# A change to a kernel

A Trainium2 kernel in raw Bass. Each change is traced through the code before it is run; then its result is given, and at the end why.

## The inputs

The reference program's inputs, by name, type and shape:

~~~text
L0_attn_x: float32 [4, 256, 256]
L0_attn_w_qkv: float32 [256, 768]
L0_attn_q_scale: float32 [16]
L0_attn_k_scale: float32 [16]
L0_attn_norm1_w: float32 [256]
L0_attn_norm2_w: float32 [256]
L0_attn_gg_w1: float32 [256, 64]
L0_attn_gg_w2: float32 [64, 1]
L0_attn_w_o: float32 [256, 256]
L0_attn_mem_w1: float32 [256, 1024]
L0_attn_mem_w2: float32 [1024, 256]
L0_attn_ffn_w1: float32 [256, 682]
L0_attn_ffn_w3: float32 [256, 682]
L0_attn_ffn_w2: float32 [682, 256]
L0_ffn_W_up: float32 [256, 256]
L0_ffn_W_down: float32 [256, 256]
L0_ffn_W_gate: float32 [8, 256]
L0_ffn_W_expert: float32 [256, 256]
L1_attn_W_DKV_w: float32 [64, 256]
L1_attn_W_DKV_b: float32 [64]
L1_attn_W_UK_w: float32 [2048, 64]
L1_attn_W_UK_b: float32 [2048]
L1_attn_W_UV_w: float32 [2048, 64]
L1_attn_W_UV_b: float32 [2048]
L1_attn_W_KR_w: float32 [64, 128]
L1_attn_W_KR_b: float32 [64]
L1_attn_W_DQ_w: float32 [192, 256]
L1_attn_W_DQ_b: float32 [192]
L1_attn_W_UQ_w: float32 [2048, 192]
L1_attn_W_UQ_b: float32 [2048]
L1_attn_W_QR_w: float32 [64, 128]
L1_attn_W_QR_b: float32 [64]
L1_attn_W_O_w: float32 [256, 2048]
L1_attn_W_O_b: float32 [256]
L1_ffn_gate_w: float32 [16, 256]
L1_ffn_w1: float32 [16, 352, 256]
L1_ffn_w2: float32 [16, 256, 176]
L1_ffn_shared_w1: float32 [704, 256]
L1_ffn_shared_w2: float32 [256, 352]
~~~

## The kernel

This version passes the check below. Parts that the changes do not touch are left out, as marked.

~~~python
from contextlib import ExitStack
import numpy as np
import concourse.bass as bass
from concourse import mybir
F32 = mybir.dt.float32
R32 = mybir.dt.float32r
BF16 = mybir.dt.bfloat16
I32 = mybir.dt.int32
ALU = mybir.AluOpType
ACT = mybir.ActivationFunctionType
AX_X = mybir.AxisListType.X
T = 1024
NT = T // 128
SLOT = 832
NRAW = 3
NPART = 4
NMORE = 3
LAG = 5
NEG = -1.0e30
SM_OFF = {}
_at = 0
for _name, _n in (("ident", 128), ("cos", 32), ("sin", 32), ("qs", 16), ("ks", 16), ("dk", 2), ("dq", 2),
# ... lines 23 to 25 left out
SM_N = _at
CHUNKS = [("qkv0", 832, True), ("qkv1", 832, True)]
CHUNKS += [(f"fuse{h}", 642, False) for h in range(16)]
CHUNKS += [("wo", 512, True)]
CHUNKS += [(f"mem{j}", 512, True) for j in range(8)]
CHUNKS += [(f"ffn{j}", 768, True) for j in range(6)]
CHUNKS += [("up", 512, True), ("exp", 528, True), ("down", 512, True)]
CHUNKS += [("proj", 768, True)]
CHUNKS += [("gate", 32, True)]
CHUNKS += [(f"moe{j}", 768, True) for j in range(25)]
CH_OFF = {}
_at = 0
for _name, _n, _ in CHUNKS:
    CH_OFF[_name] = _at
    _at += _n
W_N = _at
class Engine:
    def __init__(self, sem):
        self.sem, self.count, self.todo, self.seen = sem, 0, [], {}
    def wait(self, *tokens):
        for sem, value in tokens:
            if self.seen.get(id(sem), 0) < value:
                self.seen[id(sem)] = value
                self.todo.append(lambda e, s=sem, v=value: e.wait_ge(s, v))
    def op(self, f, *tokens, signal=True):
        self.wait(*tokens)
        if signal:
            self.count += 1
            self.todo.append(lambda e: f(e).then_inc(self.sem, 1))
            return (self.sem, self.count)
        self.todo.append(f)
        return None
    def dma(self, out, in_, sem, value, *tokens):
        self.wait(*tokens)
        self.todo.append(lambda e: e.dma_start(out, in_).then_inc(sem, 16))
        return (sem, value)
    def play(self, e):
        for f in self.todo:
            f(e)
class Slot:
    def __init__(self, *parts):
        self.parts, self.free = parts, ()
class Ring:
    def __init__(self, slots):
        self.slots, self.at = slots, 0
    def take(self):
        s = self.slots[self.at % len(self.slots)]
        self.at += 1
        assert s.free is not None
        free, s.free = s.free, None
        return s, free
def build(nc, x, w, sm, sel, out):
    outer = ExitStack()
    with outer:
        def sb(name, shape, dt=F32, ctx=outer):
            return ctx.enter_context(nc.sbuf_tensor(name, shape, dt))
        def semaphore(name):
            return outer.enter_context(nc.semaphore(name))
        banks = [outer.enter_context(nc.psum_tensor(f"ps{i}", [128, 512], F32)) for i in range(8)]
        bank_free = [()] * 8
        def bank_ring(ids):
            r = Ring([Slot(banks[i]) for i in ids])
            for s, i in zip(r.slots, ids):
                s.free = bank_free[i]
            return r
        def ring_done(r, ids):
            for s, i in zip(r.slots, ids):
                bank_free[i] = s.free
        pe = Engine(semaphore("s_pe"))
        dve = Engine(semaphore("s_dve"))
        act = Engine(semaphore("s_act"))
        pool = Engine(semaphore("s_pool"))
        sp = Engine(semaphore("s_sp"))
        XO = sb("XO", [128, NT, 256])
        X1 = sb("X1", [128, NT, 256])
        NB = sb("NB", [128, NT, 256])
        AO = sb("AO", [128, NT, 256])
        AT = (sb("ATh", [128, 2, T], R32), sb("ATl", [128, 2, T], R32))
        BT = (sb("BTh", [128, 2, T], R32), sb("BTl", [128, 2, T], R32))
        SM = sb("SM", [128, SM_OFF["mask0"][0]])
        sm_ = lambda n: SM[:, SM_OFF[n][0]:SM_OFF[n][1]]
        ident = sm_("ident")
        raws = [(sb(f"wr{i}", [128, SLOT]), semaphore(f"s_w{i}")) for i in range(NRAW)]
        parts = [(sb(f"wh{i}", [128, SLOT], R32), sb(f"wl{i}", [128, SLOT], R32)) for i in range(NPART)]
        NTW = (sb("NTh", [128, 8, 256], R32), sb("NTl", [128, 8, 256], R32))
        MTW = (sb("MTh", [128, 2, 1024], R32), sb("MTl", [128, 2, 1024], R32))
        RTW = (sb("RTh", [128, 2, 16], R32), sb("RTl", [128, 2, 16], R32))
        bout = sb("bout", [128, 256])
        negh = sb("negh", [128, 128])
        st = sb("st", [128, NT, 6])
        mv = sb("mv", [128, NT, 2])
        ve = sb("ve", [128, NT])
        rs = sb("rs", [128, NT])
        r2 = sb("r2", [128, NT])
        v2 = sb("v2", [128, NT])
        s_in = semaphore("s_in")
        s_sm = semaphore("s_sm")
        s_out = semaphore("s_out")
        xv = x.rearrange("(t p) d -> p t d", p=128)
        s_x2 = semaphore("s_x2")
        n_early = SM_OFF["mask0"][0]
        t_x = [sp.dma(XO[:, 0:4, :], xv[:, 0:4, :], s_in, 16)]
        t_sm = sp.dma(SM[:, 0:n_early], sm[:, 0:n_early], s_sm, 16)
        index = {n: i for i, (n, _, _) in enumerate(CHUNKS)}
        loaded, raw_read, split_done, slot_of = {}, {}, {}, {}
        slots = [[b, (), len(CHUNKS)] for b in parts]
        def more_slots(bufs, last, token):
            slots.extend([b, token, index[last]] for b in bufs)
            pump()
        nxt = {"load": 0, "split": 0}
        def pump():
            going = True
            while going:
                going = False
                i = nxt["load"]
                if i < len(CHUNKS) and (i < NRAW or i - NRAW in raw_read):
                    name, n, _ = CHUNKS[i]
                    buf, sem = raws[i % NRAW]
                    free = (raw_read[i - NRAW],) if i >= NRAW else ()
                    loaded[i] = sp.dma(buf[:, 0:n], w[:, CH_OFF[name]:CH_OFF[name] + n], sem, 16 * (i // NRAW + 1), *free)
                    nxt["load"] += 1
                    going = True
                i = nxt["split"]
                while i < len(CHUNKS) and not CHUNKS[i][2]:
                    i += 1
                nxt["split"] = i
                if i < len(CHUNKS) and i in loaded:
                    open_ = [q for q in slots if q[1] is not None and i <= q[2]]
                    if open_:
                        slot = min(open_, key=lambda q: (q[2], q[3] if len(q) > 3 else 0))
                        n = CHUNKS[i][1]
                        raw, (hi, lo) = raws[i % NRAW][0], slot[0]
                        free, slot[1] = slot[1], None
                        slot_of[i] = slot
                        t = pool.op(lambda e, raw=raw, hi=hi, n=n: e.tensor_scalar(
                            hi[:, 0:n], raw[:, 0:n], 1.0, 0.0, ALU.mult, ALU.add), loaded[i], *free)
                        t = pool.op(lambda e, raw=raw, hi=hi, lo=lo, n=n: e.tensor_tensor(
                            lo[:, 0:n], raw[:, 0:n], hi[:, 0:n].bitcast(F32), ALU.subtract), t)
                        split_done[i] = raw_read[i] = t
                        nxt["split"] += 1
                        going = True
        def chunk(name):
            i = index[name]
            if CHUNKS[i][2]:
                hi, lo = slot_of[i][0]
                return hi, lo, split_done[i]
            return raws[i % NRAW][0], None, loaded[i]
        def chunk_done(name, token):
            i = index[name]
            if CHUNKS[i][2]:
                slot_of[i][1:] = [(token,), slot_of[i][2], i]
            else:
                raw_read[i] = token
            pump()
        t_negh = pool.op(lambda e: e.memset(negh[:, :], -0.5))
        pump()
        t_x.append(sp.dma(XO[:, 4:8, :], xv[:, 4:8, :], s_x2, 16))
        s_mk = semaphore("s_mk")
        masks = AO[:, :, :].rearrange("p t d -> p (t d)")[:, 0:896]
        t_mk = sp.dma(masks, sm[:, n_early:], s_mk, 16)
        def mm3(o, terms, *tokens, first=True, last=True, skip=False, signal=True):
            n = len(terms)
            pe.wait(*tokens)
            t = None
            for i, ((lh, ll), (rh, rl)) in enumerate(terms):
                for c, (a, b) in enumerate(((lh, rh), (lh, rl), (ll, rh))):
                    fin = i == n - 1 and c == 2
                    t = pe.op(lambda e, a=a, b=b, s=(first and i == 0 and c == 0), p=(last and fin):
                              e.matmul(o, a, b, start=s, stop=p, skip_group_check=skip), signal=fin and signal)
            return t
        def split_from(hi, lo, src, *tokens, scale=None):
            if scale is None:
                a = act.op(lambda e: e.copy(hi, src), *tokens)
                return dve.op(lambda e: e.tensor_tensor(lo, src, hi.bitcast(F32), ALU.subtract), a)
            a = act.op(lambda e: e.activation(hi, src, ACT.Copy, scale=scale), *tokens)
            return dve.op(lambda e: e.scalar_tensor_tensor(out=lo, in0=src, scalar=scale, in1=hi.bitcast(F32),
                                                           op0=ALU.mult, op1=ALU.subtract), a)
        def turn(src, dst, ring, half, ready, free=(), scale=None):
            done = []
            for k in range(2):
                s, fr = ring.take()
                b = s.parts[0]
                for c in range(4):
                    t = pe.op(lambda e, c=c, k=k, b=b: e.transpose(b[:, c * 128:(c + 1) * 128],
                              src[:, half * 4 + c, k * 128:(k + 1) * 128], ident), ready[c], t_sm, *fr,
                              signal=c == 3)
                sl = slice(half * 512, half * 512 + 512)
                t = split_from(dst[0][:, k, sl], dst[1][:, k, sl], b[:, :], t, *free,
                               scale=None if scale is None else scale[:, k:k + 1])
                s.free = (t,)
                done.append(t)
            return done[-1]
        def tilemean(src, half, ready, tiles=(0, 1, 2, 3)):
            for c in tiles:
                t = half * 4 + c
                a = dve.op(lambda e, t=t: e.bn_stats(st[:, t, :], src[:, t, :]), ready[c], signal=True)
                a = dve.op(lambda e, t=t: e.bn_aggr(mv[:, t, :], st[:, t, :]), a)
            return a
        def rsqrt_small(o, i, *tokens):
            n = i.shape[-1]
            return pool.op(lambda e: e.tensor_tensor(o, i, negh[:, 0:n], ALU.pow), t_negh, *tokens)
        def rsqrt_newton(y, v, hx, tmp, *tokens):
            dve.op(lambda e: e.tensor_scalar(hx, v, -0.5, None, ALU.mult), *tokens)
            d = dve.op(lambda e: e.tensor_scalar(y.bitcast(I32), v.bitcast(I32), -0.5, 1597463007.0, ALU.mult, ALU.add))
            for _ in range(3):
                d = dve.op(lambda e: e.tensor_tensor(tmp, y, y, ALU.mult), d)
                d = dve.op(lambda e: e.tensor_tensor(tmp, tmp, hx, ALU.mult), d)
                d = dve.op(lambda e: e.scalar_tensor_tensor(out=y, in0=tmp, scalar=1.5, in1=y, op0=ALU.add,
                                                            op1=ALU.mult), d)
            return d
        def layernorm(src, dst, half, ready, free=(), tiles=(0, 1, 2, 3)):
            return layernorm_apply(src, dst, half, layernorm_rstd(half, tilemean(src, half, ready, tiles)), free)
        def layernorm_rstd(half, a):
            hs = slice(half * 4, half * 4 + 4)
            a = dve.op(lambda e: e.tensor_scalar(ve[:, hs], mv[:, hs, 1], 1e-5, None, ALU.add), a)
            return rsqrt_small(rs[:, hs], ve[:, hs], a)
        def layernorm_apply(src, dst, half, p, free=()):
            out_ = []
            for c in range(4):
                t = half * 4 + c
                out_.append(dve.op(lambda e, t=t: e.tensor_scalar(dst[:, t, :], src[:, t, :], mv[:, t, 0:1],
                                   rs[:, t:t + 1], ALU.subtract, ALU.mult), p, *free))
            return out_
        l0 = ExitStack()
        VK = sb("VK", [128, NT, 16 * 33], ctx=l0)
        QKT = sb("QKT", [128, 4, T], ctx=l0)
        KB = [sb("KB0", [128, 8, 256], ctx=l0)]
        identb = sb("identb", [128, 128], BF16, ctx=l0)
        mb0 = sb("mb0", [128, 512], BF16, ctx=l0)
        mb1 = sb("mb1", [128, 384], BF16, ctx=l0)
        mx = sb("mx", [128, 6, 4], ctx=l0)
        rc = sb("rc", [128, 4, 8], ctx=l0)
        rg = sb("rg", [128, 4, 8], ctx=l0)
        lq = ExitStack()
        QKf = [sb(f"QKf{i}", [128, 512], ctx=lq) for i in range(4)]
        QSf = [sb(f"QSf{i}", [128, 512], ctx=lq) for i in range(4)]
        QRf = [sb(f"QRf{i}", [128, 512], ctx=lq) for i in range(2)]
        sso = sb("sso", [128, NT * 32], ctx=lq)
        rq = sb("rq", [128, NT * 32], ctx=lq)
        hx = sb("hx", [128, 64], ctx=lq)
        ntmp = sb("ntmp", [128, 64], ctx=lq)
        CT = sb("CT", [128, 2, 2, 16], ctx=lq)
        ST = sb("ST", [128, 2, 2, 16], ctx=lq)
        gth = sb("gth", [128, 2, 64], ctx=lq)
        gsl = sb("gsl", [128, 2, 64], ctx=lq)
        gj = sb("gj", [128, 64], ctx=lq)
        gz = sb("gz", [128, NT], ctx=lq)
        gt = sb("gt", [128, NT], ctx=lq)
        gq = sb("gq", [128, NT], ctx=lq)
        cosv = sm_("cos").rearrange("p (t d) -> p t d", t=2)
        sinv = sm_("sin").rearrange("p (t d) -> p t d", t=2)
        for s_, f_, nm in ((0, 0.25, "qs"), (1, 1.0, "ks")):
            sc = sm_(nm)
            full = sc.unsqueeze(1).to_broadcast([128, 2, 16])
            lowb = sc[:, 0:8].unsqueeze(1).to_broadcast([128, 2, 8])
            highb = sc[:, 8:16].unsqueeze(1).to_broadcast([128, 2, 8])
            dve.op(lambda e, s_=s_, f_=f_, full=full: e.scalar_tensor_tensor(
                out=CT[:, :, s_, :], in0=cosv, scalar=f_, in1=full, op0=ALU.mult, op1=ALU.mult), t_sm)
            dve.op(lambda e, s_=s_, f_=f_, highb=highb: e.scalar_tensor_tensor(
                out=ST[:, :, s_, 0:8], in0=sinv[:, :, 0:8], scalar=f_, in1=highb, op0=ALU.mult, op1=ALU.mult))
            t_tab = dve.op(lambda e, s_=s_, f_=f_, lowb=lowb: e.scalar_tensor_tensor(
                out=ST[:, :, s_, 8:16], in0=sinv[:, :, 8:16], scalar=f_, in1=lowb, op0=ALU.mult, op1=ALU.mult))
        vk4 = VK[:, :, :].rearrange("p t (h e) -> p t h e", h=16)
        t_ones = pool.op(lambda e: e.memset(vk4[:, :, :, 32:33], 1.0))
        f_m0, f_m1, f_n, f_b = bank_ring((0,)), bank_ring((1,)), bank_ring((2,)), bank_ring((3,))
        sbias, fb = f_b.take()
        def fuse(h):
            raw, _, tw = chunk(f"fuse{h}")
            uq, uk, uv, wo_ = raw[:, 0:256], raw[:, 256:321], raw[:, 321:385], raw[:, 386:642]
            buv = raw[:, 385:386]
            if h % 4 == 0:
                fuse.m = [f_m0.take(), f_m1.take()]
            if h % 4 == 0:
                fuse.tok = []
            for k in range(2):
                s, fr = fuse.m[k]
                p = pe.op(lambda e, s=s, k=k, h=h: e.matmul(s.parts[0][:, (h % 4) * 65:(h % 4) * 65 + 65],
                          uq[:, k * 128:(k + 1) * 128], uk, start=True, stop=True), tw, *fr)
            if h % 2 == 0:
                fuse.n = f_n.take()
            s, fr = fuse.n
            lo_ = 64 * (h % 2)
            pn = pe.op(lambda e, s=s, lo_=lo_: e.matmul(s.parts[0][lo_:lo_ + 64, 0:256], uv, wo_, start=True, stop=True), *fr)
            pb = pe.op(lambda e, h=h: e.matmul(sbias.parts[0][:, 0:256], buv.to_broadcast([128, 128]), wo_, start=h == 0,
                                               stop=h == 15), *fb)
            chunk_done(f"fuse{h}", pb)
            if h % 2 == 1:
                j = h // 2
                t = split_from(NTW[0][:, j, :], NTW[1][:, j, :], s.parts[0][:, 0:256], pn)
                s.free = (t,)
            if h % 4 == 3:
                j = h // 4
                for k in range(2):
                    s, fr = fuse.m[k]
                    v = s.parts[0][:, 0:260].rearrange("p (h c) -> p h c", c=65)
                    mh_, ml_ = (m[:, k, j * 256:j * 256 + 256].rearrange("p (h c) -> p h c", c=64) for m in MTW)
                    t = split_from(mh_, ml_, v[:, :, 0:64], p)
                    t = split_from(RTW[0][:, k, 4 * j:4 * j + 4], RTW[1][:, k, 4 * j:4 * j + 4], v[:, :, 64], t)
                    s.free = (t,)
                fuse.done = t
            if h == 15:
                fuse.bias = dve.op(lambda e: e.tensor_tensor(bout[:, :], sbias.parts[0][:, 0:256], sm_("bo"), ALU.add), pb)
                sbias.free = (fuse.bias,)
                for r, ids in ((f_m0, (0,)), (f_m1, (1,)), (f_n, (2,)), (f_b, (3,))):
                    ring_done(r, ids)
        ring4 = bank_ring((4, 5, 6, 7))
        t_h = [None, None]
        xn, rd0 = {}, {}
        def first_norm(half):
            hs = slice(half * 4, half * 4 + 4)
            xn[half] = layernorm(XO, X1, half, [t_x[half]] * 4)
            a = dve.op(lambda e, hs=hs: e.tensor_tensor(v2[:, hs], rs[:, hs], rs[:, hs], ALU.mult))
            a = dve.op(lambda e, hs=hs: e.tensor_tensor(v2[:, hs], v2[:, hs], mv[:, hs, 1], ALU.mult), a)
            a = dve.op(lambda e, hs=hs: e.tensor_scalar(v2[:, hs], v2[:, hs], 1e-6, None, ALU.add), a)
            p = rsqrt_small(r2[:, hs], v2[:, hs], a)
            rd0[half] = [dve.op(lambda e, t=t: e.tensor_scalar(NB[:, t, :], X1[:, t, :], r2[:, t:t + 1], None, ALU.mult), p,
                                xn[half][t % 4]) for t in range(half * 4, half * 4 + 4)]
        def first_turn(half):
            t_h[half] = turn(NB, AT, ring4, half, rd0[half], scale=sm_("nw")[:, 0:2])
        qkf = Ring([Slot(b) for b in QKf])
        qsf = Ring([Slot(b) for b in QSf])
        qrf = Ring([Slot(b) for b in QRf])
        w0h, w0l, t_w0 = chunk("qkv0")
        w1h, w1l, t_w1 = chunk("qkv1")
        t_vk, t_qkt, t_rope = [None] * NT, [None] * NT, [None] * NT
        t_gz, t_v, held, t_sq = [None] * NT, [None] * NT, {}, [None] * NT
        def project(t):
            tt = t % 2
            ts_ = slice(t * 128, (t + 1) * 128)
            sa, fa = ring4.take()
            ba = sa.parts[0]
            xs = [(AT[0][:, k, ts_], AT[1][:, k, ts_]) for k in range(2)]
            pa = mm3(ba[:, :], [(xs[0], (w0h[:, 0:512], w0l[:, 0:512])), (xs[1], (w1h[:, 0:512], w1l[:, 0:512]))],
                     t_h[t // 4], t_w0, t_w1, *fa)
            sv, fv = ring4.take()
            bv = sv.parts[0]
            project.last = mm3(bv[:, 0:320], [(xs[0], (w0h[:, 512:832], w0l[:, 512:832])),
                                              (xs[1], (w1h[:, 512:832], w1l[:, 512:832]))], *fv)
            s1, f1 = qkf.take()
            s2, f2 = qsf.take()
            QK, QS = s1.parts[0], s2.parts[0]
            a1 = act.op(lambda e: e.activation(QS[:, :], ba[:, :], ACT.Square), pa, *f2)
            a2 = act.op(lambda e: e.copy(QK[:, :], ba[:, :]), *f1)
            sa.free = (a2,)
            t_v[t] = act.op(lambda e: e.copy(vk4[:, t, :, 0:16], bv[:, 0:256].rearrange("p (h d) -> p h d", h=16)),
                            project.last)
            a4 = act.op(lambda e: e.activation(gth[:, tt, :], bv[:, 256:320], ACT.Tanh, scale=0.5),
                        *([t_gz[t - 2]] if t >= 2 else []))
            t_sq[t] = dve.op(lambda e: e.tensor_reduce(sso[:, t * 32:t * 32 + 32], QS[:, :].rearrange("p (h d) -> p h d", d=16),
                                                       AX_X, ALU.add), a1)
            d = dve.op(lambda e: e.scalar_tensor_tensor(out=gsl[:, tt, :], in0=gth[:, tt, :], scalar=1.0,
                       in1=bv[:, 256:320], op0=ALU.add, op1=ALU.mult), a4)
            sv.free = (d,)
            t_gz[t] = dve.op(lambda e: e.tensor_tensor_reduce(gj[:, :], gsl[:, tt, :], sm_("ggw2"), 0.5, 0.0,
                             ALU.mult, ALU.add, gz[:, t:t + 1]), d, *([t_gz[t - 1]] if t else []))
            held[t] = (s1, s2, a2)
        def head_norms(b):
            cs = slice(b * 64, b * 64 + 64)
            d = dve.op(lambda e: e.tensor_scalar(sso[:, cs], sso[:, cs], 1.0 / 16, 1e-6, ALU.mult, ALU.add), t_sq[2 * b + 1])
            t_rope[2 * b] = t_rope[2 * b + 1] = rsqrt_newton(rq[:, cs], sso[:, cs], hx[:, :], ntmp[:, :], d)
            ag = act.op(lambda e: e.activation(gt[:, 2 * b:2 * b + 2], gz[:, 2 * b:2 * b + 2], ACT.Tanh, scale=0.5),
                        t_gz[2 * b + 1])
            held[("g", b)] = dve.op(lambda e: e.scalar_tensor_tensor(out=gq[:, 2 * b:2 * b + 2], in0=gt[:, 2 * b:2 * b + 2],
                                    scalar=1.0, in1=sm_("dk"), op0=ALU.add, op1=ALU.mult), ag)
        def rotate(t):
            tt = t % 2
            s1, s2, a2 = held[t]
            s3, f3 = qrf.take()
            QK, QS, QR = s1.parts[0], s2.parts[0], s3.parts[0]
            d = dve.op(lambda e: e.tensor_tensor(
                QK[:, :].rearrange("p (h d) -> p h d", d=16), QK[:, :].rearrange("p (h d) -> p h d", d=16),
                rq[:, t * 32:t * 32 + 32].unsqueeze(2).to_broadcast([128, 32, 16]), ALU.mult), a2, t_rope[t])
            q4 = QK[:, :].rearrange("p (s h d) -> p s h d", s=2, d=16)
            o4 = QS[:, :].rearrange("p (s h d) -> p s h d", s=2, d=16)
            r4 = QR[:, :].rearrange("p (s h d) -> p s h d", s=2, d=16)
            for lo_ in (0, 8):
                for s_ in range(2):
                    pq = pool.op(lambda e, lo_=lo_, s_=s_: e.tensor_tensor(
                        o4[:, s_, :, lo_:lo_ + 8], q4[:, s_, :, 8 - lo_:16 - lo_],
                        ST[:, tt, s_, lo_:lo_ + 8].unsqueeze(1).to_broadcast([128, 16, 8]), ALU.mult), d, t_tab)
            for s_ in range(2):
                dc = dve.op(lambda e, s_=s_: e.tensor_tensor(
                    r4[:, s_], q4[:, s_], CT[:, tt, s_, :].unsqueeze(1).to_broadcast([128, 16, 16]), ALU.mult), d, *f3)
            held[t] = (s1, s2, s3, dc, pq)
        def rotated(t):
            tt = t % 2
            s1, s2, s3, dc, pq = held[t]
            QS, QR = s2.parts[0], s3.parts[0]
            dr = dve.op(lambda e: e.tensor_tensor(QR[:, :], QR[:, :], QS[:, :], ALU.add), dc, pq)
            s1.free = (dc, pq)
            s2.free = (dr,)
            t_vk[t] = dve.op(lambda e: e.tensor_scalar(
                vk4[:, t, :, 16:32], QR[:, 256:512].rearrange("p (h d) -> p h d", d=16),
                gq[:, t:t + 1], None, ALU.mult), dr, held[("g", t // 2)])
            held[t] = (s3, dr)
        def turned_qk(t):
            s3, dr = held[t]
            QR = s3.parts[0]
            bs, fr = ring4.take()
            b = bs.parts[0]
            for c in range(4):
                p = pe.op(lambda e, c=c: e.transpose(b[:, c * 128:(c + 1) * 128], QR[:, c * 128:(c + 1) * 128], ident),
                          dr, *fr, signal=c == 3)
            t_qkt[t] = act.op(lambda e: e.copy(QKT[:, :, t * 128:(t + 1) * 128],
                                               b[:, :].rearrange("p (c n) -> p c n", c=4)), p)
            bs.free = (t_qkt[t],)
            s3.free = (p, t_vk[t])
        first_norm(0)
        fuse(0)
        fuse(1)
        first_turn(0)
        first_norm(1)
        nf = 2
        kbr = Ring([Slot(KB[0])])
        kb_now = {}
        def make_kb(b, g):
            s, fr = kbr.take()
            for h in range(8):
                eng = dve if h % 2 else pool
                tk = eng.op(lambda e, h=h, s=s: e.tensor_scalar(
                    s.parts[0][:, h, :], QKT[:, 2 + g, b * 256:(b + 1) * 256], sm_("mh")[:, h:h + 1], 0.0,
                    ALU.mult, ALU.add), t_qkt[2 * b], t_qkt[2 * b + 1], *fr)
                if h == 6:
                    tp = tk
            kb_now[(b, g)] = (s, (tp, tk))
        for b in range(5):
            for t in (2 * b, 2 * b + 1):
                if b < 4:
                    project(t)
                    for _ in range(2):
                        if nf < 16:
                            fuse(nf)
                            nf += 1
# ... lines 459 to 465 left out
            if b == 3:
                chunk_done("qkv0", project.last)
                chunk_done("qkv1", project.last)
            if b < 4:
                head_norms(b)
                rotate(2 * b)
                rotate(2 * b + 1)
            if b == 3:
                make_kb(0, 0)
                t_cb = act.op(lambda e: e.copy(identb[:, :], ident), t_sm)
                t_cb = act.op(lambda e: e.copy(mb0[:, :], masks[:, 0:512]), t_mk)
                t_cb = act.op(lambda e: e.copy(mb1[:, :], masks[:, 512:896]))
        ring_done(ring4, (4, 5, 6, 7))
        lq_end = (last_of(pe), last_of(act), last_of(dve), last_of(pool))
        lq.close()
        KB.append(sb("KB1", [128, 8, 256], ctx=l0))
        P0 = [sb(f"P0{i}", [128, 4, 128], ctx=l0) for i in range(2)]
        P1 = [sb(f"P1{i}", [128, 2, 256], ctx=l0) for i in range(3)]
        SS = [sb(f"SS{i}", [128, 512], ctx=l0) for i in range(2)]
        PT = [sb(f"PT{i}", [128, 512], ctx=l0) for i in range(3)]
        for b in P1:
            t_p1z = pool.op(lambda e, b=b: e.memset(b[:, :, 0:64], 0.0), *lq_end)
        rS, rT, rO, rM = bank_ring((0, 1, 2)), bank_ring((3, 4)), bank_ring((5, 6)), bank_ring((7,))
        pr0 = Ring([Slot(b) for b in P0])
# ... lines 490 to 506 left out
        def scores(u):
# ... lines 508 to 510 left out
            bk = s.parts[0]
            n = 512 if qt == 0 else 384
            cols = slice(0, 128) if qt == 0 else slice(64, 256)
            pe.op(lambda e: e.matmul(bk[:, 0:n], QKT[:, g, b * 256 + qt * 128:b * 256 + qt * 128 + 128],
                                     kb.parts[0][:, h0:h0 + nh, cols], start=True, stop=False), *tk, *fr, signal=False)
            p = pe.op(lambda e: e.matmul(bk[:, 0:n], identb[:, :], (mb0 if qt == 0 else mb1)[:, :], start=False,
                                         stop=True), t_cb)
            if h0 + nh == 8 and qt == 1:
                kb.free = (p,)
            sm1, fm = mxr.take()
# ... lines 521 to 524 left out
            d2 = dve.op(lambda e: e.tensor_tensor(s2.parts[0][:, 0:n].rearrange("p (h k) -> p h k", h=nh), v,
                                                  m[:, 0:nh].unsqueeze(2).to_broadcast([128, nh, n // nh]),
                                                  ALU.subtract), d1, *f2)
            s.free = (d2,)
            sm1.free = (d2,)
            s3, f3 = (pr0 if qt == 0 else pr1).take()
            dst = s3.parts[0][:, :, :] if qt == 0 else s3.parts[0][:, :, 64:256]
            a = act.op(lambda e: e.activation(dst, s2.parts[0][:, 0:n].rearrange("p (h k) -> p h k", h=nh), ACT.Exp),
                       d2, *f3)
            s2.free = (a,)
            return s3, a
        def turns(u, s3, a):
# ... lines 537 to 544 left out
            s4, f4 = ptr.take()
            a = act.op(lambda e: e.copy(s4.parts[0][:, :], bk[:, :]), p, *f4)
            s.free = (a,)
            return s4, a
        obank = {}
        def weigh(u, s4, a):
# ... lines 551 to 556 left out
            for i in range(nh):
                h = h0 + i
                o = bk[:, h * 33:(h + 1) * 33]
                H = 8 * g + h
                if qt == 0:
                    p = pe.op(lambda e, o=o, i=i, H=H: e.matmul(o, s4.parts[0][:, i * 128:(i + 1) * 128], vk4[:, t, H, :],
                              start=True, stop=True), a, t_v[t], t_ones, t_vk[t], *fo, signal=i == nh - 1)
                else:
                    for k in range(2):
                        p = pe.op(lambda e, o=o, i=i, k=k, H=H: e.matmul(
                            o, s4.parts[0][:, (2 * i + k) * 128:(2 * i + k + 1) * 128], vk4[:, t - 1 + k, H, :],
                            start=k == 0, stop=k == 1), a, t_v[t], t_ones, t_vk[t], *fo,
                            signal=i == nh - 1 and k == 1)
            s4.free = (p,)
            if h0 + nh < 8:
# ... lines 572 to 574 left out
            c1, c2 = sr.parts
            d = dve.op(lambda e: e.reciprocal(c1, o3[:, :, 32]), p, *fr)
            d1 = dve.op(lambda e: e.tensor_scalar(c2, c1, sm_("dq")[:, qt:qt + 1], None, ALU.mult), d)
            hd = slice(g * 128, g * 128 + 128)
            d2 = dve.op(lambda e: e.tensor_tensor(AO[:, t, hd].rearrange("p (h d) -> p h d", d=16), o3[:, :, 0:16],
                                                  c1.unsqueeze(2).to_broadcast([128, 8, 16]), ALU.mult))
            d3 = dve.op(lambda e: e.tensor_tensor(NB[:, t, hd].rearrange("p (h d) -> p h d", d=16), o3[:, :, 16:32],
                                                  c2.unsqueeze(2).to_broadcast([128, 8, 16]), ALU.mult), d1, t_h[1])
            so.free = (d3,)
            sr.free = (d3,)
# ... lines 585 to 587 left out
        def o_project(t, ring):
            hi, lo, tw = chunk("wo")
            s, fr = ring.take()
            b = s.parts[0]
            ts_ = slice(t * 128, (t + 1) * 128)
            p = mm3(b[:, 0:256], [((BT[0][:, k, ts_], BT[1][:, k, ts_]), (hi[:, k * 256:k * 256 + 256], lo[:, k * 256:k * 256 + 256]))
                                  for k in range(2)], tw, t_at[t // 4], *fr)
            t_ow[t] = act.op(lambda e: e.copy(AO[:, t, :], b[:, 0:256]), p)
            s.free = (t_ow[t],)
            if t == NT - 1:
                chunk_done("wo", p)
        def turn_qm(half, ring):
            t_qm[half] = turn(NB, AT, ring, half, t_ao[half * 4:half * 4 + 4])
        def turn_at(half, ring):
            t_at[half] = turn(AO, BT, ring, half, t_ao[half * 4:half * 4 + 4])
# ... lines 603 to 605 left out
        s_out_, t_out_ = {}, {}
        n = len(units)
        for i in range(n + 3):
            if 0 <= i - 2 < n:
                t_out_[i - 2] = turns(units[i - 2], *s_out_[i - 2])
            if i < n:
                if i % 6 == 3 and i // 6 + 1 < 8:
                    j = i // 6 + 1
                    make_kb(j // 2, j % 2)
# ... lines 615 to 622 left out
        ring_done(rM, (7,))
        l0_end = (last_of(pe), last_of(act), last_of(dve), last_of(pool))
        l0.close()
        top = sb("top", [128, NT, 8])
# ... lines 627 to 629 left out
        tp8 = sb("tp8", [128, NT, 8])
        nm = sb("nm", [128, 4, NT])
        chr_ = sb("chr", [128, NT, 16], R32)
        cl = sb("cl", [128, NT, 32])
# ... lines 634 to 636 left out
        HH = [(sb(f"HHh{i}", [128, 512], R32, ctx=mlp), sb(f"HHl{i}", [128, 512], R32, ctx=mlp)) for i in range(3)]
# ... lines 638 to 645 left out
        def run_mlp(names, gated, ring, xin, ready, before=(), after=lambda half: (), combine=None, lag=LAG, wait_for=1, at={}):
            n = len(names)
            yfree = [bank_free[i] for i in range(4)]
            pend, pieces, tail = [], list(before), {}
            ytok = [None] * NT
            def down(j, half, hslot, th):
                hi, lo, _ = chunk(names[j])
                o = 512 if gated else 256
                for c in range(4):
                    t = half * 4 + c
                    tk = mm3(ybank(t), [((hslot.parts[0][:, c * 128:(c + 1) * 128], hslot.parts[1][:, c * 128:(c + 1) * 128]),
                                         (hi[:, o:o + 256], lo[:, o:o + 256]))], th, *(yfree[t // 2] if j == 0 else ()),
                             first=(j == 0 and t % 2 == 0), last=j == n - 1, skip=True, signal=c == 3 or j == n - 1)
                    ytok[t] = tk
                hslot.free = (tk,)
# ... lines 661 to 666 left out
            def step(j, half):
                hi, lo, tw = chunk(names[j])
                sl = slice(half * 512, half * 512 + 512)
                xs = [(xin[0][:, k, sl], xin[1][:, k, sl]) for k in range(2)]
                got = []
                cc = combine is not None and j >= 3
                for part in range(2 if gated else 1):
                    sg, fg = ring.take()
                    o = part * 256
                    pg = mm3(sg.parts[0][:, :], [((hi[:, o + k * 128:o + k * 128 + 128], lo[:, o + k * 128:o + k * 128 + 128]),
                                                  xs[k]) for k in range(2)], tw, ready[half], *fg)
                    got.append((sg, pg))
                if cc:
                    sc, fc = ring.take()
                    pc = combine(sc.parts[0], j - 3, sl, *fc)
                s1, f1 = t1r.take()
                s2, f2 = t2r.take()
                A, B = s1.parts[0], s2.parts[0]
# ... lines 685 to 688 left out
                if gated:
# ... lines 690 to 694 left out
                    if cc:
                        d = dve.op(lambda e, c=sc.parts[0]: e.tensor_tensor(B[:, :], B[:, :], c[:, :], ALU.mult), d, pc)
                        sc.free = (d,)
                else:
                    d = dve.op(lambda e: e.scalar_tensor_tensor(out=B[:, :], in0=A[:, :], scalar=1.0, in1=A[:, :],
                                                                op0=ALU.add, op1=ALU.mult), a, *f2)
# ... lines 701 to 711 left out
            for i, (j, half) in enumerate(order):
# ... lines 713 to 715 left out
                step(j, half)
                if len(pend) > wait_for:
                    down(*pend.pop(0))
                if (j, half) in at:
# ... lines 720 to 727 left out
        def ybank(t):
            return banks[t // 2][:, (t % 2) * 256:(t % 2) * 256 + 256]
        ring4 = bank_ring((4, 5, 6, 7))
        turn_qm(1, ring4)
        def second_half():
            turn_at(1, ring4)
            for t in range(4, 8):
                o_project(t, ring4)
        t_x1, t_xo, t_x, t_x2 = [None] * NT, [None] * NT, [None] * NT, [None] * NT
        t_hf, t_hm = [None, None], [None, None]
        def after_mem(half, y):
            def one(t):
                s1, f1 = t1r.take()
                A = s1.parts[0]
                a = act.op(lambda e: e.activation(A[:, 0:256], ybank(t), ACT.Tanh, scale=0.5), y[t | 1], *f1)
                bank_free[t // 2] = (a,)
                d = dve.op(lambda e: e.scalar_tensor_tensor(out=A[:, 0:256], in0=A[:, 0:256], scalar=1.0,
                           in1=AO[:, t, :], op0=ALU.add, op1=ALU.mult), a, t_ow[t])
                d = dve.op(lambda e: e.scalar_tensor_tensor(out=X1[:, t, :], in0=A[:, 0:256], scalar=0.5,
                           in1=X1[:, t, :], op0=ALU.mult, op1=ALU.add), d)
                s1.free = (d,)
                t_x1[t] = d
            def pair(c):
                one(half * 4 + c)
                one(half * 4 + c + 1)
            def norm():
                hs = slice(half * 4, half * 4 + 4)
                a = tilemean(X1, half, t_x1[half * 4:half * 4 + 4])
                a = dve.op(lambda e: e.tensor_tensor(v2[:, hs], mv[:, hs, 0], mv[:, hs, 0], ALU.mult), a)
                a = dve.op(lambda e: e.scalar_tensor_tensor(out=v2[:, hs], in0=v2[:, hs], scalar=1e-6,
                           in1=mv[:, hs, 1], op0=ALU.add, op1=ALU.add), a)
                p = rsqrt_small(r2[:, hs], v2[:, hs], a)
                norm.rd = [dve.op(lambda e, t=t: e.tensor_scalar(NB[:, t, :], X1[:, t, :], r2[:, t:t + 1], None, ALU.mult),
                                  p, t_qm[1]) for t in range(half * 4, half * 4 + 4)]
            def turned():
                for t in range(half * 4, half * 4 + 4):
                    t_xo[t] = pool.op(lambda e, t=t: e.tensor_tensor(XO[:, t, :], XO[:, t, :], X1[:, t, :], ALU.add),
                                      t_x1[t])
                t_hf[half] = turn(NB, BT, ring4, half, norm.rd, scale=sm_("nw")[:, 2:4])
            return [lambda: pair(0), lambda: pair(2), norm] + [lambda: None] * (1 - half) + [turned]
        rest = run_mlp([f"mem{j}" for j in range(8)], False, ring4, AT, t_qm, before=[second_half], after=after_mem,
                       wait_for=2)
        t_hn = [None, None]
        def after_ffn(half, y):
            def add():
                for t in range(half * 4, half * 4 + 4):
                    t_x[t] = dve.op(lambda e, t=t: e.tensor_tensor(XO[:, t, :], XO[:, t, :], ybank(t), ALU.add),
                                    y[t | 1], t_xo[t])
                    bank_free[t // 2] = (t_x[t],)
            def mean():
                mean.a = tilemean(XO, half, t_x[half * 4:half * 4 + 4])
            def norm():
                norm.rd = layernorm_apply(XO, NB, half, layernorm_rstd(half, mean.a), free=(t_hf[half],))
            def turned():
                t_hn[half] = turn(NB, AT, ring4, half, norm.rd)
# ... lines 783 to 852 left out
        QH = [(sb(f"QHh{i}", [128, 8, 256], R32, ctx=l1), sb(f"QHl{i}", [128, 8, 256], R32, ctx=l1)) for i in range(2)]
        UT = (sb("UTh", [128, 4, 256], R32, ctx=l1), sb("UTl", [128, 4, 256], R32, ctx=l1))
        CD = (sb("CDh", [128, T], R32, ctx=l1), sb("CDl", [128, T], R32, ctx=l1))
        x1f = X1[:, :, :].rearrange("p t d -> p (t d)")
        aof = AO[:, :, :].rearrange("p t d -> p (t d)")
        CF = x1f[:, 0:1024]
        CN = x1f[:, 1024:1536].rearrange("p (t c) -> p t c", t=NT)
        rr = sb("rr", [128, NT, 16], ctx=l1)
        rrs = sb("rrs", [128, NT, 16], ctx=l1)
        PB = [sb(f"PB{i}", [128, 4, 256], ctx=l1) for i in range(3)]
        PN = [aof[:, i * 512:i * 512 + 512] for i in range(4)]
# ... lines 864 to 866 left out
        SC = float(1.0 / np.sqrt(128.0))
# ... lines 868 to 941 left out
        def l1_exp(b, j, got):
# ... lines 943 to 953 left out
            P = sp_.parts[0]
# ... lines 955 to 961 left out
        def l1_norm(ss, sp_, a):
            m, P = ss.parts[0], sp_.parts[0]
            d = dve.op(lambda e: e.reciprocal(m[:, 16:20], m[:, 12:16]), a)
            ready = []
            for c in range(4):
                t = pool.op(lambda e, c=c: e.tensor_scalar(P[:, c, :], P[:, c, :], m[:, 16 + c:17 + c], 1.0, ALU.mult,
                                                           ALU.mult), d)
                if c % 2:
                    ready.append(t)
            ss.free = (t,)
            return sp_, ready
        def l1_turns(b, j, sp_, ready):
            P = sp_.parts[0]
# ... lines 975 to 989 left out
        def l1_weigh(b, j, got):
            s, fr = rU.take()
            bk = s.parts[0]
            for i, (s4, a) in enumerate(got):
                o = 64 * i
                for kc in range(2):
                    p = pe.op(lambda e, kc=kc, o=o, s4=s4: e.matmul(bk[o:o + 64, :], CN[:, 2 * b + kc, :],
                              s4.parts[0][:, kc * 256:kc * 256 + 256], start=kc == 0, stop=kc == 1),
                              a, t_cn[b // 2], *fr, signal=kc == 1)
                s4.free = (p,)
            return s, p
        def l1_keep_hi(s, p):
            su, fr = utr.take()
            return s, su, act.op(lambda e: e.copy(su.parts[0], s.parts[0]), p, *fr)
        def l1_keep_lo(s, su, a):
            s.free = (dve.op(lambda e: e.tensor_tensor(su.parts[1], s.parts[0], su.parts[0].bitcast(F32), ALU.subtract), a),)
            return su, s.free[0]
        t_x3 = [None] * NT
        def l1_out(b, j, su, ready):
            for qt in range(2):
                qs_ = slice(qt * 128, qt * 128 + 128)
                p = mm3(banks[7][:, qt * 256:qt * 256 + 256], [((su.parts[0][:, qs_], su.parts[1][:, qs_]),
                        (NTW[0][:, j, :], NTW[1][:, j, :]))], ready, *(bank_free[7] if j == 0 else ()),
                        first=j == 0 and qt == 0, last=j == 7, skip=True)
            su.free = (p,)
            return p
        def l1_add(b, p):
            v = XO[:, 2 * b:2 * b + 2, :]
            d = dve.op(lambda e: e.tensor_tensor(v, v, banks[7][:, :].rearrange("p (t n) -> p t n", t=2), ALU.add), p)
            bank_free[7] = (d,)
            t_x3[2 * b] = t_x3[2 * b + 1] = dve.op(lambda e: e.tensor_tensor(
                v, v, bout[:, :].unsqueeze(1).to_broadcast([128, 2, 256]), ALU.add), d, fuse.bias)
        t_h4 = [None, None]
        rd4 = [None, None]
        def last_norm(half):
            rd4[half] = layernorm(XO, NB, half, t_x3[half * 4:half * 4 + 4], free=(t_hl[half],),
                                  tiles=(2, 3) if half else (0, 1, 2, 3))
        def last_turn(half, ring):
            t_h4[half] = turn(NB, AT, ring, half, rd4[half], free=(t_cq[1],))
# ... lines 1029 to 1070 left out
        def half1_norm():
            rd_l[1] = layernorm_apply(XO, NB, 1, layernorm_rstd(1, ffn_down.mean), free=(t_hn[1],))
        def turn1(k):
            s, fr = rM.take()
            bk = s.parts[0]
            for c in range(4):
                t = pe.op(lambda e, c=c: e.transpose(bk[:, c * 128:(c + 1) * 128], NB[:, 4 + c, k * 128:(k + 1) * 128],
                                                     ident), rd_l[1][c], *fr, signal=c == 3)
            t_hl[1] = split_from(AT[0][:, k, 512:1024], AT[1][:, k, 512:1024], bk[:, :], t)
            s.free = (t_hl[1],)
# ... lines 1081 to 1134 left out
        HH = [(sb(f"VVh{i}", [128, 512], R32, ctx=m1), sb(f"VVl{i}", [128, 512], R32, ctx=m1)) for i in range(3)]
# ... lines 1136 to 1145 left out
        s_sel = semaphore("s_sel")
# ... lines 1147 to 1149 left out
        def spread(half):
            s, fr = ring4.take()
            for c in range(4):
                p = pe.op(lambda e, c=c: e.transpose(s.parts[0][0:32, c * 128:(c + 1) * 128],
                          cl[:, half * 4 + c, :], ident), gates[half], *fr)
            t_ct[half] = act.op(lambda e: e.copy(CTr[:, half * 512:half * 512 + 512], s.parts[0][0:32, :]), p)
            s.free = (t_ct[half],)
        def combine(b, j, sl, *fr):
            return pe.op(lambda e: e.matmul(b[:, :], SELr[:, j * 128:(j + 1) * 128], CTr[:, sl], start=True, stop=True),
                         t_sel, t_ct[sl.start // 512], *fr)
        ov = out.rearrange("(t p) d -> p t d", p=128)
        sent = []
        def after_moe(half, y):
            def one(c):
                t = half * 4 + c
                d = dve.op(lambda e: e.tensor_tensor(XO[:, t, :], XO[:, t, :], ybank(t), ALU.add), y[t | 1])
                sent.append(sp.dma(ov[:, t, :], XO[:, t, :], s_out, 16 * len(sent) + 16, d))
            return [lambda c=c: one(c) for c in range(4)]
# ... lines 1168 to 1179 left out
            def _(e):
                sp.play(e)
            @block.tensor
            def _(e):
                pe.play(e)
            @block.vector
            def _(e):
                dve.play(e)
            @block.scalar
            def _(e):
                act.play(e)
            @block.gpsimd
            def _(e):
                pool.play(e)
def last_of(engine):
    return (engine.sem, engine.count)
def _layout(i):
    f = np.float32
    a = {k: np.asarray(v) for k, v in i.items()}
    def kmajor(m):
        return m.reshape(-1, 128, m.shape[-1]).transpose(1, 0, 2).reshape(128, -1)
    def pad(m, n, axis):
        w = [(0, 0)] * m.ndim
        w[axis] = (0, n - m.shape[axis])
        return np.pad(m, w)
# ... lines 1205 to 1240 left out
    def put(name, v):
        sm[:, SM_OFF[name][0]:SM_OFF[name][1]] = v
# ... lines 1243 to 1247 left out
    cos, sin = np.cos(fr).astype(f), np.sin(fr).astype(f)
# ... lines 1249 to 1270 left out
    put("mask0", np.tile(m0, (1, 4)))
    put("mask1", np.tile(m1, (1, 2)))
# ... lines 1273 to 1277 left out
def kernel(**inputs):
    import concourse.bacc as _bacc
    from concourse import mybir as _mybir
    from concourse.bass_utils import run_bass_kernel_spmd as _run
    nc = _bacc.Bacc("TRN2", target_bir_lowering=False, num_devices=1)
    arrays = {f"in_{k}": np.ascontiguousarray(v) for k, v in _layout(inputs).items()}
    args = [nc.dram_tensor(k, v.shape, _mybir.dt.from_np(v.dtype), kind="ExternalInput").ap() for k, v in arrays.items()]
    o = nc.dram_tensor("out_dram", (T, 256), F32, kind="ExternalOutput").ap()
    build(nc, *args, o)
    r = _run(nc, [arrays], core_ids=[0])
    return r.results[0]["out_dram"].reshape(4, 256, 256)
~~~

## The check

Each version is built for the chip and then run in the instruction-level simulator with its race detector on. The run must end, and the outputs must be finite and agree with the reference within bounds. A version can fail by a data race, a semaphore race, a deadlock, NaN or inf, wrong values, a read of memory that it has not written, or a refusal by the build. The simulator fills memory that was never written with NaN and refuses most reads of bytes that still belong to an earlier tile.

## Change 1, to the kernel above

~~~diff
--- before.py
+++ after.py
@@ -133,7 +133,7 @@
             slots.extend([b, token, index[last]] for b in bufs)
             pump()
         nxt = {"load": 0, "split": 0}
-        def pump():
+        def pump(until=len(CHUNKS)):
             going = True
             while going:
                 going = False
@@ -149,7 +149,7 @@
                 while i < len(CHUNKS) and not CHUNKS[i][2]:
                     i += 1
                 nxt["split"] = i
-                if i < len(CHUNKS) and i in loaded:
+                if i < until and i in loaded:
                     open_ = [q for q in slots if q[1] is not None and i <= q[2]]
                     if open_:
                         slot = min(open_, key=lambda q: (q[2], q[3] if len(q) > 3 else 0))
@@ -157,10 +157,15 @@
                         raw, (hi, lo) = raws[i % NRAW][0], slot[0]
                         free, slot[1] = slot[1], None
                         slot_of[i] = slot
-                        t = pool.op(lambda e, raw=raw, hi=hi, n=n: e.tensor_scalar(
-                            hi[:, 0:n], raw[:, 0:n], 1.0, 0.0, ALU.mult, ALU.add), loaded[i], *free)
-                        t = pool.op(lambda e, raw=raw, hi=hi, lo=lo, n=n: e.tensor_tensor(
-                            lo[:, 0:n], raw[:, 0:n], hi[:, 0:n].bitcast(F32), ALU.subtract), t)
+                        if i < 2:
+                            t = act.op(lambda e, raw=raw, hi=hi, n=n: e.copy(hi[:, 0:n], raw[:, 0:n]), loaded[i])
+                            t = dve.op(lambda e, raw=raw, hi=hi, lo=lo, n=n: e.tensor_tensor(
+                                lo[:, 0:n], raw[:, 0:n], hi[:, 0:n].bitcast(F32), ALU.subtract), t)
+                        else:
+                            t = pool.op(lambda e, raw=raw, hi=hi, n=n: e.tensor_scalar(
+                                hi[:, 0:n], raw[:, 0:n], 1.0, 0.0, ALU.mult, ALU.add), loaded[i], *free)
+                            t = pool.op(lambda e, raw=raw, hi=hi, lo=lo, n=n: e.tensor_tensor(
+                                lo[:, 0:n], raw[:, 0:n], hi[:, 0:n].bitcast(F32), ALU.subtract), t)
                         split_done[i] = raw_read[i] = t
                         nxt["split"] += 1
                         going = True
@@ -178,8 +183,8 @@
                 raw_read[i] = token
             pump()
         t_negh = pool.op(lambda e: e.memset(negh[:, :], -0.5))
-        pump()
         t_x.append(sp.dma(XO[:, 4:8, :], xv[:, 4:8, :], s_x2, 16))
+        pump(0)
         s_mk = semaphore("s_mk")
         masks = AO[:, :, :].rearrange("p t d -> p (t d)")[:, 0:896]
         t_mk = sp.dma(masks, sm[:, n_early:], s_mk, 16)
@@ -272,19 +277,6 @@
         gz = sb("gz", [128, NT], ctx=lq)
         gt = sb("gt", [128, NT], ctx=lq)
         gq = sb("gq", [128, NT], ctx=lq)
-        cosv = sm_("cos").rearrange("p (t d) -> p t d", t=2)
-        sinv = sm_("sin").rearrange("p (t d) -> p t d", t=2)
-        for s_, f_, nm in ((0, 0.25, "qs"), (1, 1.0, "ks")):
-            sc = sm_(nm)
-            full = sc.unsqueeze(1).to_broadcast([128, 2, 16])
-            lowb = sc[:, 0:8].unsqueeze(1).to_broadcast([128, 2, 8])
-            highb = sc[:, 8:16].unsqueeze(1).to_broadcast([128, 2, 8])
-            dve.op(lambda e, s_=s_, f_=f_, full=full: e.scalar_tensor_tensor(
-                out=CT[:, :, s_, :], in0=cosv, scalar=f_, in1=full, op0=ALU.mult, op1=ALU.mult), t_sm)
-            dve.op(lambda e, s_=s_, f_=f_, highb=highb: e.scalar_tensor_tensor(
-                out=ST[:, :, s_, 0:8], in0=sinv[:, :, 0:8], scalar=f_, in1=highb, op0=ALU.mult, op1=ALU.mult))
-            t_tab = dve.op(lambda e, s_=s_, f_=f_, lowb=lowb: e.scalar_tensor_tensor(
-                out=ST[:, :, s_, 8:16], in0=sinv[:, :, 8:16], scalar=f_, in1=lowb, op0=ALU.mult, op1=ALU.mult))
         vk4 = VK[:, :, :].rearrange("p t (h e) -> p t h e", h=16)
         t_ones = pool.op(lambda e: e.memset(vk4[:, :, :, 32:33], 1.0))
         f_m0, f_m1, f_n, f_b = bank_ring((0,)), bank_ring((1,)), bank_ring((2,)), bank_ring((3,))
@@ -333,20 +325,25 @@
         xn, rd0 = {}, {}
         def first_norm(half):
             hs = slice(half * 4, half * 4 + 4)
-            xn[half] = layernorm(XO, X1, half, [t_x[half]] * 4)
-            a = dve.op(lambda e, hs=hs: e.tensor_tensor(v2[:, hs], rs[:, hs], rs[:, hs], ALU.mult))
-            a = dve.op(lambda e, hs=hs: e.tensor_tensor(v2[:, hs], v2[:, hs], mv[:, hs, 1], ALU.mult), a)
-            a = dve.op(lambda e, hs=hs: e.tensor_scalar(v2[:, hs], v2[:, hs], 1e-6, None, ALU.add), a)
-            p = rsqrt_small(r2[:, hs], v2[:, hs], a)
-            rd0[half] = [dve.op(lambda e, t=t: e.tensor_scalar(NB[:, t, :], X1[:, t, :], r2[:, t:t + 1], None, ALU.mult), p,
+            a = tilemean(XO, half, [t_x[half]] * 4)
+            a = dve.op(lambda e: e.tensor_scalar(ve[:, hs], mv[:, hs, 1], 1e-5, None, ALU.add), a)
+            p = rsqrt_small(rs[:, hs], ve[:, hs], a)
+            a = dve.op(lambda e: e.reciprocal(v2[:, hs], ve[:, hs]), a)
+            a = dve.op(lambda e: e.tensor_tensor(v2[:, hs], v2[:, hs], mv[:, hs, 1], ALU.mult), a)
+            a = dve.op(lambda e: e.tensor_scalar(v2[:, hs], v2[:, hs], 1e-6, None, ALU.add), a)
+            p2 = rsqrt_small(r2[:, hs], v2[:, hs], a)
+            if half == 0:
+                pump(1)
+            xn[half] = layernorm_apply(XO, X1, half, p)
+            rd0[half] = [dve.op(lambda e, t=t: e.tensor_scalar(NB[:, t, :], X1[:, t, :], r2[:, t:t + 1], None, ALU.mult), p2,
                                 xn[half][t % 4]) for t in range(half * 4, half * 4 + 4)]
+            if half == 0:
+                pump(2)
         def first_turn(half):
             t_h[half] = turn(NB, AT, ring4, half, rd0[half], scale=sm_("nw")[:, 0:2])
         qkf = Ring([Slot(b) for b in QKf])
         qsf = Ring([Slot(b) for b in QSf])
         qrf = Ring([Slot(b) for b in QRf])
-        w0h, w0l, t_w0 = chunk("qkv0")
-        w1h, w1l, t_w1 = chunk("qkv1")
         t_vk, t_qkt, t_rope = [None] * NT, [None] * NT, [None] * NT
         t_gz, t_v, held, t_sq = [None] * NT, [None] * NT, {}, [None] * NT
         def project(t):
@@ -431,6 +428,21 @@
             bs.free = (t_qkt[t],)
             s3.free = (p, t_vk[t])
         first_norm(0)
+        w0h, w0l, t_w0 = chunk("qkv0")
+        w1h, w1l, t_w1 = chunk("qkv1")
+        cosv = sm_("cos").rearrange("p (t d) -> p t d", t=2)
+        sinv = sm_("sin").rearrange("p (t d) -> p t d", t=2)
+        for s_, f_, nm in ((0, 0.25, "qs"), (1, 1.0, "ks")):
+            sc = sm_(nm)
+            full = sc.unsqueeze(1).to_broadcast([128, 2, 16])
+            lowb = sc[:, 0:8].unsqueeze(1).to_broadcast([128, 2, 8])
+            highb = sc[:, 8:16].unsqueeze(1).to_broadcast([128, 2, 8])
+            dve.op(lambda e, s_=s_, f_=f_, full=full: e.scalar_tensor_tensor(
+                out=CT[:, :, s_, :], in0=cosv, scalar=f_, in1=full, op0=ALU.mult, op1=ALU.mult), t_sm)
+            dve.op(lambda e, s_=s_, f_=f_, highb=highb: e.scalar_tensor_tensor(
+                out=ST[:, :, s_, 0:8], in0=sinv[:, :, 0:8], scalar=f_, in1=highb, op0=ALU.mult, op1=ALU.mult))
+            t_tab = dve.op(lambda e, s_=s_, f_=f_, lowb=lowb: e.scalar_tensor_tensor(
+                out=ST[:, :, s_, 8:16], in0=sinv[:, :, 8:16], scalar=f_, in1=lowb, op0=ALU.mult, op1=ALU.mult))
         fuse(0)
         fuse(1)
         first_turn(0)
~~~

### Trace

1. Hunks in order.
   - `pump(until=len(CHUNKS))`: the split branch now tests `i < until`.
   - The split body: for `i < 2`, ACT writes hi and DVE writes lo. Other chunks stay on Pool. Touches wr0/wr1, wh0/wl0, wh1/wl1.
   - The bare `pump()` after the memset goes. The second XO load is queued first, then `pump(0)`.
   - The CT/ST table block leaves its old place.
   - `first_norm` is opened up: rs and r2 from Pool, v2 from `reciprocal(ve)`, with `pump(1)` and `pump(2)` inside for half 0.
   - `chunk("qkv0")`, `chunk("qkv1")` and the table block now follow `first_norm(0)`.

2. Pump by hand. In `pump(0)`, i = 0, 1, 2 satisfy `i < NRAW`, so qkv0, qkv1 and fuse0 are loaded into wr0, wr1, wr2 with semaphore values 16. Load 3 needs `3 - NRAW in raw_read`, which is empty. The split pointer is 0 and 0 < 0 is false, so the loop ends.
   - `pump(1)`: load 3 is still barred, split 0 runs, raw_read[0] is set, going is True. The next pass loads fuse1 (index 3) into wr0 with value 32, waiting on raw_read[0]. Split 1 < 1 is false; load 4 lacks raw_read[1].
   - `pump(2)`: split 1 runs, load 4 (fuse2) goes into wr1. The pointer then skips the fuse chunks to 18 ("wo"), and 18 < 2 is false.
   - `fuse(0)` calls `chunk("fuse0")`, which reads loaded[2], set. `fuse(1)` reads loaded[3], set. Later `chunk_done` calls use the default bound, so splits from 18 resume as before.

3. Does any unbounded `pump()` run between, splitting chunk 0 too early or twice? The printed callers are `more_slots` and `chunk_done`; none is reached before `fuse(0)`. `chunk("qkv0")` reads slot_of[0] and split_done[0], both set inside `first_norm(0)`, which precedes it. `project` reads `w0h` and `t_w0` as closure names and is first called in the b loop, later. No missing key or unbound name.

4. The new split for chunk 0. ACT: `e.copy(hi[:, 0:n], raw[:, 0:n]), loaded[i]`; DVE: lo from raw and hi, waiting on the ACT token. The ACT operation drops `*free`; is a wait lost? At this point slots hold `[b, (), len(CHUNKS)]`, so free is `()`. Chunk 0 takes slot 0, which becomes None, and chunk 1 takes slot 1, also `()`. Nothing is lost.
   - DVE reads raw without its own wait on the load, but the ACT increment it waits for comes from an instruction that waited for the full 16. That orders the landing before the read.
   - PE reads hi and lo after `t_w0, t_w1`, DVE tokens; each DVE subtraction waited for ACT, so hi is covered too.
   - Legality: ACT copying F32 into an R32 tile and DVE subtracting into R32 with `bitcast(F32)` are the operations of `split_from`, here with an SBUF source. All engines that touch these are allowed SBUF; both DVE inputs start at partition 0, hence one quadrant. Width 832 lies below ScalarE's SBUF limit.

5. Reuse of wr0 and wh0. Load 3 overwrites wr0 after raw_read[0], the DVE token, which follows the ACT read and is itself the DVE read. Both readers are finished. s_w0 goes from 16 to 32 only after ACT passed its wait for 16, so no wait can be met by the wrong DMA. Reuse of wh0/wl0 waits on `project.last`, a PE token after `t_w0`; the engine that writes next, Pool, is therefore behind ACT and DVE.

6. Could the queues deadlock? SP order: XO first half, SM, XO second half, loads 0, 1, 2, masks, then load 3 waiting on DVE. DVE order: statistics of half 0 (XO first half), ve, reciprocal, two more v2 operations, subtraction 0 (needs ACT, which needs load 0), four applies (need Pool p), four r2 scalings (need p2), subtraction 1 (needs load 1), tables (need t_sm). Every DMA needed lies ahead of the first SP wait. Pool: memsets, p, p2; p2 needs v2 from DVE operations placed ahead of any DVE wait on Pool. ACT's first two copies need only loads 0 and 1. No cycle.

7. `first_norm` arithmetic. Before, v2 = rs·rs·var + 1e-6, with rs = (var+1e-5)^-0.5. Now v2 = var/(var+1e-5) + 1e-6: the same quantity apart from rounding. v2 is written by the reciprocal before the in-place multiply reads it, and each step waits on the previous token `a`.
   - Is ve ready for the reciprocal? `a` is its token at that moment; `p = rsqrt_small(...)` does not rebind `a`. Pool and DVE both only read ve.
   - `lambda e: ... hs` without a default captures the local of one call; half 0 and half 1 have separate frames and hs is never rebound.
   - `layernorm_apply(XO, X1, half, p)` waits for rs through p; mv was finished before ve, whose token p waited for. The r2 scaling waits p2 and the matching X1 token. The old first v2 multiply leaned on DVE having waited p; its replacement no longer reads rs, so that dependence is gone.

8. Half 1. `t_x[1]` is still the second list entry, on s_x2. Slices 4:8 of ve, rs, v2, r2, st, mv do not overlap half 0. `pump` is skipped. Later writers of v2 and ve are DVE, after DVE has waited p2.

9. The moved table block took with it DVE's wait on `t_sm`. Which DVE reads of SM now precede it? `first_norm(0)` reads XO, st, mv, ve, rs, v2, r2 and X1, never SM. The split subtractions read raw and hi. `turn` with `nw`, `fuse.bias` with `bo`, and `ggw2` all come after the block. On ACT, the scale operand in `turn` follows a PE transpose that waited `t_sm`. CT and ST are first read in `rotate`: Pool waits `t_tab` in the printed lines, and DVE reads CT after d, a much later token of its own queue. This suspicion closes on the placement before `fuse(0)`.

10. Remaining places. Pool lost its first two splits: did a later Pool or PE operation rely on Pool's order there? `t_ones` is waited explicitly in `weigh`, and t_w0 is used only as a token. No buffer, bank or semaphore is added, so space is unchanged. Parts of `weigh` and `step` are left out; the diff does not alter them.

11. Weighing. No fault was found. The riskiest new access is DVE's read of raw and hi in the chunk 0 and 1 split, together with the reload of wr0; it is closed by the trailing `t` in the DVE subtraction and by `split_done[i] = raw_read[i] = t`. The next risk, SM read before it lands, is closed by `t_sm` on the first table operation. The forecast is that the version will pass.

Verdict before the run: it passes the check (chance of passing: 94 in 100).

### Result

The version passed the check.

## Why change 1 passed

A near version failed with a data race:

~~~text
RaceCondition: Single-core race (core 0)
READ(ve) without proper synchronization with prior op WRITE(ve) which is DVE instruction #9, but this READ is only synchronized with DVE instructions through #8.
Prior Instruction I-5006 : DVE TensorScalarPtr wait:S[s_dve]>=8 out=[dt.float32@ve_set:[[8, 128], [1, 4]]] in=[dt.float32@mv_set+1:[[16, 128], [2, 4]], 0.00001] op0=AluOpType.add reverse0=False op1=AluOpType.bypass reverse1=False apply_transpose=False is_tensor_scalar_addr=False is_scalar_tensor_tensor=False is_tensor_tensor_scan=False negate_second_output=False  update:S[s_dve]++1
[cut]
~~~

From that version to this one:

~~~diff
--- before.py
+++ after.py
@@ -329,5 +329,5 @@
             a = dve.op(lambda e: e.tensor_scalar(ve[:, hs], mv[:, hs, 1], 1e-5, None, ALU.add), a)
             p = rsqrt_small(rs[:, hs], ve[:, hs], a)
-            a = dve.op(lambda e: e.reciprocal(v2[:, hs], ve[:, hs]))
+            a = dve.op(lambda e: e.reciprocal(v2[:, hs], ve[:, hs]), a)
             a = dve.op(lambda e: e.tensor_tensor(v2[:, hs], v2[:, hs], mv[:, hs, 1], ALU.mult), a)
             a = dve.op(lambda e: e.tensor_scalar(v2[:, hs], v2[:, hs], 1e-6, None, ALU.add), a)
~~~

The easiest break lies in the opened-up `first_norm`. The old first v2 multiply passed no token but was safe: `layernorm_apply` ahead of it had already made DVE wait for `p`, the Pool operation that wrote `rs`. The new first step reads `ve`, written by the DVE instruction traced just before it. `p` is waited for only later, by the applies.

What keeps it right is the trailing `a` in `e.reciprocal(v2[:, hs], ve[:, hs]), a)`. The near version differs in that token alone.

Its message fits by count. Four tiles of `bn_stats` and `bn_aggr` make eight DVE instructions, so the write of `ve` is #9, and its own wait is `S[s_dve]>=8`. Without `a`, the next DVE instruction is covered only through #8. The printed part names the write; the reader is likely the reciprocal, the only line that differs.

The rule comes from the message and the Trainium skill's Vector engine page: DVE order and its drain do not make a read after a write on the same engine safe, and stale values were measured on trn2 with no semaphore between the two. This four-column case on a chip: not run.

The trace in hindsight. Step 7 decided it: it puts v2's chain under the rule "each step waits on the previous token `a`" and asks outright whether `ve` is ready for the reciprocal. It also sees that the old multiply "leaned on DVE having waited p", which explains why that multiply needed no token.

Recounted: "wo" is index 18 (2 qkv plus 16 fuse), loads 0 to 2 go out in `pump(0)`, and loads 3 and 4 follow splits 0 and 1.

Step 11 names the chunk split as the riskiest access; the near run shows that the `ve` read breaks once its token is dropped, and it does not test the split. The pass settles, in the simulator, the reload of wr0 and the moved `t_sm` wait. Step 10 notes left-out lines without resting on them.

To carry over. When a chain in raw Bass is rewritten so that a step reads a fresh result of its own DVE queue instead of one already covered by an earlier cross-engine wait, check that the new step passes the writer's token.
